# A change to a kernel

A Trainium2 kernel in raw Bass. Each change is traced through the code before it is run; then its result is given, and at the end why.

## The inputs

From the reference program:

~~~python
kernel_name = 'mk_seq_preln_d1_jaxref_r4_1ec1fd'
~~~

The reference program's inputs, by name, type and shape:

~~~text
L0_attn_u: float32 [2, 4096, 256]
L0_attn_W_in: float32 [4640, 256]
L0_attn_conv_w: float32 [4352, 4]
L0_attn_conv_b: float32 [4352]
L0_attn_z_bias: float32 [256]
L0_attn_D: float32 [32]
L0_attn_W_out: float32 [256, 256]
L0_ffn_weight: float32 [256, 256]
L0_ffn_bias: float32 [256]
L0_ffn_delta_w: float32 [256, 8]
L0_ffn_delta_act: float32 [1]
~~~

## The kernel

This version passes the check below. Parts that the changes do not touch are left out, as marked.

~~~python
from contextlib import ExitStack
import concourse.bass as bass
from concourse import mybir
ALU = mybir.AluOpType
ACT = mybir.ActivationFunctionType
F32, F16, BF16, I32 = mybir.dt.float32, mybir.dt.float16, mybir.dt.bfloat16, mybir.dt.int32
AX = mybir.AxisListType
P = 128
D = 256
KT = D // P
NH = 32
HD = D // NH
NS = 64
T = 512
Q = 64
NC = T // Q
NSUB = T // P
NP = NH // 2
TAPS = 4
HALO = 4
QUART = NH // 2 // NSUB
HT = T // 2
HX = P + HALO
QB = 32
NQB = D // QB
EPS = 1e-5
TINY = 1e-30
U_SCALE = 1024.0
W_EXP = 13
EXPONENT = 0x7F800000
MAGIC = 1.5 * 2.0 ** 22
LN2 = 0.6931471805599453
CH_B, CH_C, CH_Z, CH_A = D, D + NH * NS, D + 2 * NH * NS, 2 * D + 2 * NH * NS
PARTS = [(0, 0), (0, 1), (1, 0)]
class Steps:
    def __init__(self, sem, names, lead=0):
        self.sem, self.names, self.lead = sem, names.split(), lead
    def after(self, name, turn):
        return (turn + self.lead) * len(self.names) + self.names.index(name) + 1
    def turns(self, n):
        return (n + self.lead) * len(self.names)
class Dmas:
    def __init__(self, sem):
        self.sem = sem
    def done(self, n):
        return n * 16 + 16
def build(nc, u, w_in, conv_w, conv_b, z_bias, d_skip, w_out, f_w, f_b, f_dw, f_da, constf, constb, out):
    NB, L, _ = u.shape
    BPB = L // T
    NBLK = NB * BPB
    NG = NBLK * NP
    u_v = u.rearrange("b (n p) d -> (b n) p d", p=P)
    out_v = out.rearrange("b (n p) d -> (b n) p d", p=P)
    with ExitStack() as ctx:
        def sb(name, shape, dt=F32):
            return ctx.enter_context(nc.sbuf_tensor(name, shape, dt))
        def sem(name):
            return ctx.enter_context(nc.semaphore(name))
        wpair_d = nc.dram_tensor("wpair_d", [NP + 2, P, 2 * KT * 2 * P], F16).ap()
        par_d = nc.dram_tensor("par_d", [NP + 2, P, 10], F32).ap()
        cs_d = nc.dram_tensor("cs_d", [NBLK, NH, 3, T], BF16).ap()
        ecs_d = nc.dram_tensor("ecs_d", [NBLK, NH, T], F32).ap()
        y_d = nc.dram_tensor("y_d", [NG, P, 2 * Q], F32).ap()
        CF = sb("CF", [P, constf.shape[1]])
        CB = sb("CB", [P, 768], BF16)
# ... lines 66 to 73 left out
        WX = sb("WX", [P, 2, KT, 2, P], F16)
        WZ = sb("WZ", [P, 2, KT, 2, P], F16)
        WA = sb("WA", [P, 2, KT, 2, P], F16)
        PX = sb("PX", [P, 2, 5])
        UZ = sb("UZ", [P, 2])
        UA = sb("UA", [P, 2])
        ZB = sb("ZB", [P, 2])
        DSK = sb("DSK", [P, 2])
        WOT = sb("WOT", [P, 2, D])
        WQT = sb("WQT", [P, KT, 3, D], BF16)
        FBP = sb("FBP", [3, D], BF16)
        UT = [sb(f"UT{e}", [P, KT, 2, HALO + T], F16) for e in range(2)]
        X = [sb(f"X{e}", [P, NSUB, D]) for e in range(2)]
        WDT = [sb(f"WDT{e}", [P, NSUB, NH]) for e in range(2)]
        XS = [sb(f"XS{e}", [P, 2, T]) for e in range(2)]
        GZ = [sb(f"GZ{e}", [P, 2, T]) for e in range(2)]
        D0 = sb("D0", [P, 2 * NP, HD, NC + 1])
        SST = sb("SST", [P, NP, HD])
        POW = sb("POW", [P, 1])
        LNA = [sb("UA_in", [P, D]), sb("XN", [P, D]), sb("STA", [P, 6]), sb("MVA", [P, 2]),
               sb("VEA", [P, 1]), sb("RSTDA", [P, 1])]
        XT = sb("XT", [P, 2, P])
        ZT = sb("ZT", [P, 2, 2, P])
        AB = sb("AB", [NH, 8, P])
        CSP = sb("CSP", [NH, 3, P], BF16)
        DM = sb("DM", [NH, NP, 2])
        UC = sb("UC", [P, D])
        YL = sb("YL", [P, 2, 2, 2, Q])
        ECS = sb("ECS", [P, 2, P])
        GT = sb("GT", [P, 2, P])
        LNC = [sb("XR", [P, D]), sb("XNC", [P, D]), sb("STC", [P, 6]), sb("MVC", [P, 2]),
               sb("VEC", [P, 1]), sb("RSTDC", [P, 1])]
        QX = sb("QX", [P, 2 * D])
        QM = sb("QM", [P, 2 * D])
        QE = sb("QE", [P, 3, 2 * NQB])
        XQ = sb("XQ", [P, D], BF16)
        XQT = sb("XQT", [P, KT, P], BF16)
        OUT = sb("OUT", [P, D])
        WP = [sb(f"WP{e}", [P, 2, KT, 2, P], F16) for e in range(2)]
        PAR = [sb(f"PAR{e}", [P, 2, 5]) for e in range(2)]
        ROWS = [sb(f"ROWS{e}", [12, T], BF16) for e in range(2)]
        ROWM = [sb(f"ROWM{e}", [12, NSUB, 2, Q], BF16) for e in range(2)]
        BC = [sb(f"BC{e}", [P, 2, T]) for e in range(2)]
        XD = [sb(f"XD{e}", [P, NSUB, 80]) for e in range(2)]
        XW = [sb(f"XW{e}", [P, NSUB, 32]) for e in range(2)]
        YSB = [sb(f"YSB{e}", [P, 2 * Q]) for e in range(2)]
        BTK = sb("BTK", [P, NSUB, P])
        TAP = [sb(f"TAP{tile}", [P, T]) for tile in range(2)]
        LM = sb("LM", [P, T])
        MM = sb("MM", [P, T])
        DAT = sb("DAT", [P, HD, NC + 1])
        SC = sb("SC", [P, HD, NC + 1])
        SP = [sb(f"SP{e}", [P, NSUB, 96]) for e in range(2)]
        WR = sb("WR", [P, 2, D])
        CWR = sb("CWR", [P, 2, 5])
        WS = sb("WS", [P, 4, 2])
        WHL = sb("WHL", [P, 2, KT, 2, P], F16)
        WPAR = sb("WPAR", [P, 2, 5])
        WO = sb("WO", [P, 2, D])
        FW = sb("FW", [P, 2 * D])
        FDW = sb("FDW", [P, 2, NQB])
        FDA = sb("FDA", [P, 1])
        FS = sb("FS", [P, 3, 2 * NQB + 1])
        FB = sb("FB", [1, D])
        FBS = sb("FBS", [1, 3, D], BF16)
        FBR = sb("FBR", [1, 2, D])
        ps = [ctx.enter_context(nc.psum_tensor(f"ps{i}", [P, 2, 512], F32)) for i in range(4)]
        psB, psC = ps[0], ps[1]
# ... lines 142 to 153 left out
        ld_u, ld_uc = sem("ld_u"), sem("ld_uc")
        st_w, st_cs, st_out = Dmas(sem("st_w")), Dmas(sem("st_cs")), Dmas(sem("st_out"))
# ... lines 156 to 159 left out
        WP_DMAS, ROW_DMAS, Y_DMAS, CS_DMAS = 2, 3, 6, 2
        zeroed = sem("zeroed")
        w_dve = Steps(sem("w_dve"), "max floor expo scale undo scaled high low cw par", lead=1)
        w_pe = Steps(sem("w_pe"), "transposed")
        o_dve = Steps(sem("o_dve"), "wout amax floor expo inv inv2 step xs clip bits clamp up q wq wq2 wq3 "
                                    "p1 r1 p2 r2 p3 b1 s1 b2 s2 b3")
        o_act = Steps(sem("o_act"), "tanh down up")
        o_pe = Steps(sem("o_pe"), "wout wq")
        h_dve = Steps(sem("h_dve"), "halo")
        a_dve = Steps(sem("a_dve"), "stats aggr eps norm ut_low x20 x10 x00 x21 x11 x01 "
                                    "relu dt cs tail p1 r1 p2 r2 p3 dm d0", lead=1)
        a_act = Steps(sem("a_act"), "ut_high x30 x31 abs z0 z1 ez lz sig e ln wd ecs x_tok wdt", lead=1)
        a_pe = Steps(sem("a_pe"), "ut x a z x_tok wdt d0", lead=1)
        a_pool = Steps(sem("a_pool"), "rstd xs gate", lead=1)
        f_pe = Steps(sem("f_pe"), "b c", lead=2)
        f_act = Steps(sem("f_act"), "b3 b c3 c", lead=2)
        f_dve = Steps(sem("f_dve"), "b1 b c1 c", lead=2)
        f_pool = Steps(sem("f_pool"), "b xd xw c", lead=2)
        b_pe = Steps(sem("b_pe"), "b_tok n scores0 decay scores", lead=2)
        y_pe = Steps(sem("y_pe"), "y", lead=2)
        b_act = Steps(sem("b_act"), "b_tok l", lead=2)
        y_act = Steps(sem("y_act"), "y", lead=2)
        b_dve = Steps(sem("b_dve"), "carry dat scan sp save m", lead=2)
# ... lines 183 to 186 left out
        c_pool = Steps(sem("c_pool"), "yo yd yx gate rstd", lead=1)
        blk = ctx.enter_context(nc.Block())
        WTURNS = NP + 3
        N_CONST = 2 + 1 + 2 + 5 + 4
        def at(i):
            return bass.ds(i, 1)
        def run_blocks(engine, quarter, last, start=None):
            def begin(b, p):
                if start is not None:
                    start(b, p)
            begin(1, 1)
            quarter(0, 0, 0, True, False, True)
            with engine.Fori(1, NSUB) as i:
                quarter(0, i, 0, True, False, False)
            with engine.Fori(0, (NBLK - 2) // 2) as k:
                begin(k * 2 + 2, 0)
                with engine.Fori(0, NSUB) as i:
                    quarter(k * 2 + 1, i, 1, True, True, False)
                begin(k * 2 + 3, 1)
                with engine.Fori(0, NSUB) as i:
                    quarter(k * 2 + 2, i, 0, True, True, False)
            with engine.Fori(0, NSUB) as i:
                quarter(NBLK - 1, i, 1, False, True, False)
            last()
        @blk.sync
        def _(sync):
# ... lines 213 to 232 left out
            def load_rows(base0, base1, turn):
                sync.wait_ge(w_dve.sem, w_dve.turns(turn))
                for tile, rows in enumerate((base0, base1)):
                    sync.dma_start(WR[:, tile, :], w_in[rows]).then_inc(ld_w, 16)
            def load_conv(base0, base1):
                for tile, rows in enumerate((base0, base1)):
                    sync.dma_start(CWR[:, tile, 0:4], conv_w[rows]).then_inc(ld_w, 16)
                    sync.dma_start(CWR[:, tile, 4:5],
                                   conv_b[rows].rearrange("(p a) -> p a", a=1)).then_inc(ld_w, 16)
# ... lines 242 to 255 left out
            for i in range(3):
                sync.dma_start(FBP[i:i + 1, :], FBS[:, i, :]).then_inc(ld_fb, 16)
            sync.wait_ge(st_w.sem, st_w.done(NP * 2))
            sync.dma_start(wpair_d[NP:NP + 2], wpair_d[0:2]).then_inc(st_w.sem, 16)
            sync.dma_start(par_d[NP:NP + 2], par_d[0:2]).then_inc(st_w.sem, 16)
            sync.wait_ge(st_w.sem, st_w.done(NP * 2 + 2))
            def load_weights(e, s, g):
                sync.wait_ge(f_pe.sem, f_pe.after("c", g - 2))
                sync.dma_start(WP[e][:, :, :, :, :].rearrange("p t k a m -> p (t k a m)"),
                               wpair_d[s]).then_inc(ld_wp[e], 16)
                sync.wait_ge(f_dve.sem, f_dve.after("c", g - 2))
                sync.dma_start(PAR[e][:, :, :].rearrange("p a b -> p (a b)"), par_d[s]).then_inc(ld_wp[e], 16)
            def load_rows_of(e, g):
                sync.wait_ge(b_pe.sem, b_pe.after("decay", g - 2))
                rows = cs_d.rearrange("n h a t -> (n h) a t")[bass.ds(g * 2, 2)]
                sync.dma_start(ROWS[e][6:12, :], rows.rearrange("h a t -> (h a) t")).then_inc(ld_rows[e], 16)
                for half in range(2):
                    sync.dma_start(ROWM[e][half * 3:half * 3 + 3, :, :, :],
                                   rows.rearrange("h a (s c l) -> c a s h l", s=NSUB, c=2)[half]
                                   ).then_inc(ld_rows[e], 16)
            def store_y(e, g):
                sync.wait_ge(y_act.sem, y_act.after("y", g))
                sync.dma_start(y_d[g], YSB[e][:, :]).then_inc(st_y[e].sem, 16)
            def load_a(t):
                sync.wait_ge(a_dve.sem, a_dve.after("norm", t - 1))
                sync.dma_start(LNA[0][:, :], u_v[t % (NBLK * NSUB)]).then_inc(ld_u, 16)
            def store_sums(b, i, t):
                cols = bass.ds(i * P, P)
                sync.wait_ge(a_dve.sem, a_dve.after("p3", t))
                sync.dma_start(cs_d[b][:, :, cols], CSP[:, :, :]).then_inc(st_cs.sem, 16)
                sync.wait_ge(a_act.sem, a_act.after("ecs", t))
                sync.dma_start(ecs_d[b][:, cols], AB[:, 6, :]).then_inc(st_cs.sem, 16)
            def load_c(b, i, t):
                for e in range(2):
                    sync.wait_ge(st_y[e].sem, st_y[e].done(b * (NP // 2) + NP // 2))
                sync.wait_ge(c_pool.sem, c_pool.after("gate", t - 1))
                for ct in range(2):
                    pairs = y_d[bass.ds(b * NP + ct * (NP // 2), NP // 2)].rearrange("g (s c q) x -> s c g q x", s=NSUB, c=2)
# ... lines 294 to 298 left out
                sync.wait_ge(c_dve.sem, c_dve.after("res", t - 1))
                sync.dma_start(UC[:, :], u_v[t]).then_inc(ld_uc, 16)
            def store_c(t):
                sync.wait_ge(c_dve.sem, c_dve.after("out", t))
                sync.dma_start(out_v[t], OUT[:, :]).then_inc(st_out.sem, 16)
            def quarter(b, i, p, a, c, first):
                t, j, g = b * NSUB + i, i * QUART, b * NP + i * QUART
                for s in range(QUART):
                    e = s % 2
                    if s == 0:
                        sync.wait_ge(st_cs.sem, st_cs.done((b + 1) * (NSUB * CS_DMAS)))
                    load_rows_of(e, g + s)
                    if s == 1 and a:
# ... lines 312 to 327 left out
            def last():
                store_y(0, NG - 2)
                store_y(1, NG - 1)
# ... lines 331 to 334 left out
            for e in range(2):
                sync.wait_ge(ld_wp[e], (NG // 2 + 1) * (WP_DMAS * 16))
            sync.wait_ge(st_out.sem, st_out.done(NBLK * NSUB))
        def norm_stats(dve, steps, turn, buffers):
            src, _, st, mv, ve, _ = buffers
            nc.vector.bn_stats(st[:, :], src[:, :]).then_inc(steps.sem, 1)
            dve.wait_ge(steps.sem, steps.after("stats", turn))
            nc.vector.memset(ve[:, :], EPS)
            nc.vector.bn_aggr(mv[:, :], st[:, :]).then_inc(steps.sem, 1)
            dve.wait_ge(steps.sem, steps.after("aggr", turn))
            nc.vector.tensor_tensor(ve[:, :], ve[:, :], mv[:, 1:2], ALU.add).then_inc(steps.sem, 1)
        def norm_apply(dve, steps, turn, buffers, root):
            src, dst, _, mv, _, rstd = buffers
            dve.wait_ge(root.sem, root.after("rstd", turn))
            nc.vector.tensor_scalar(dst[:, :], src[:, :], mv[:, 0:1], rstd[:, :], ALU.subtract, ALU.mult
                                    ).then_inc(steps.sem, 1)
        def quantise(dve, steps, turn, src, n, down):
            def then(ins, name):
                ins.then_inc(steps.sem, 1)
                dve.wait_ge(steps.sem, steps.after(name, turn))
            q, m = QX[:, 0:n * QB], QM[:, 0:n * QB]
            e, inv, step = QE[:, 0, 0:n], QE[:, 1, 0:n], QE[:, 2, 0:n]
            def blocks(ap):
                return ap.rearrange("p (n q) -> p n q", q=QB)
# ... lines 359 to 375 left out
        def conv_taps(dve, steps, turn, tap, par, dst, names):
            for k, name in zip(reversed(range(len(names))), names):
                nc.vector.scalar_tensor_tensor(dst, tap(k), par[:, k:k + 1], dst,
                                               ALU.mult, ALU.add).then_inc(steps.sem, 1)
                if k:
                    dve.wait_ge(steps.sem, steps.after(name, turn))
        def halves(ap):
            return ap.rearrange("p (h t) -> p h t", h=2)
        def pair_tap(ps_tile):
            return lambda k: ps_tile[:, :, k + 1:k + 1 + HT]
        def x_tap(ct):
            return lambda k: psX[:, ct * HX + k + 1:ct * HX + k + 1 + P]
        @blk.vector
        def _(dve):
# ... lines 390 to 397 left out
            def prepare(turn, loads, dst, undo, par):
                def then(ins, name):
                    ins.then_inc(w_dve.sem, 1)
                    dve.wait_ge(w_dve.sem, w_dve.after(name, turn))
                dve.wait_ge(ld_w, loads)
# ... lines 403 to 423 left out
            with dve.Fori(0, NP) as j:
                dve.wait_ge(st_w.sem, st_w.done(j * 2))
                prepare(j, j * 96 + 96, WHL, WS[:, 2, :], WPAR)
            prepare(NP, NP * 96 + 96, WX, WS[:, 2, :], PX)
            prepare(NP + 1, NP * 96 + 96 + 32, WZ, UZ[:, :], None)
            prepare(NP + 2, NP * 96 + 96 + 48, WA, UA[:, :], None)
            def then(ins, name):
                ins.then_inc(o_dve.sem, 1)
                dve.wait_ge(o_dve.sem, o_dve.after(name, 0))
            dve.wait_ge(ld_const, N_CONST * 16)
# ... lines 434 to 446 left out
            then(v.tensor_copy(WQT[:, :, 0, :], t), "p1")
            then(v.tensor_tensor(r, t, WQT[:, :, 0, :], ALU.subtract), "r1")
            then(v.tensor_copy(WQT[:, :, 1, :], r), "p2")
            then(v.tensor_tensor(r, r, WQT[:, :, 1, :], ALU.subtract), "r2")
            then(v.tensor_copy(WQT[:, :, 2, :], r), "p3")
# ... lines 452 to 459 left out
            def conv_b(e, g):
                dve.wait_ge(f_pool.sem, f_pool.after("b", g))
                conv_taps(dve, f_dve, g, pair_tap(psB), PAR[e][:, 0, :], halves(BC[e][:, 0, :]), ("b1", "b"))
            def conv_c(e, g):
                dve.wait_ge(f_pool.sem, f_pool.after("c", g))
                conv_taps(dve, f_dve, g, pair_tap(psC), PAR[e][:, 1, :], halves(BC[e][:, 1, :]), ("c1", "c"))
            def back(e, slot, d_slot, g):
                def after(name):
                    dve.wait_ge(b_dve.sem, b_dve.after(name, g))
                v.tensor_scalar(DAT[:, :, 0], SST[:, slot, :], keep[:, at(g)], None, ALU.mult).then_inc(b_dve.sem, 1)
                dve.wait_ge(b_pe.sem, b_pe.after("n", g))
                for h in range(2):
# ... lines 472 to 489 left out
            def halo(b, p):
                dve.wait_ge(a_dve.sem, a_dve.after("ut_low", b * NSUB - 1))
                dve.wait_ge(f_pe.sem, f_pe.after("c", b * NP - NP - 1))
                v.tensor_scalar(UT[p][:, :, :, 0:HALO], UT[1 - p][:, :, :, T:T + HALO], keep[:, at(b * NP)], None,
                                ALU.mult).then_inc(h_dve.sem, 1)
            def a_then(t):
                def then(ins, name):
                    ins.then_inc(a_dve.sem, 1)
                    dve.wait_ge(a_dve.sem, a_dve.after(name, t))
                return then
            def a_stats(t):
                dve.wait_ge(ld_u, t * 16 + 16)
                norm_stats(dve, a_dve, t, LNA)
            def a_low(p, i, t):
                dve.wait_ge(a_pe.sem, a_pe.after("ut", t))
                dve.wait_ge(a_act.sem, a_act.after("ut_high", t))
                cols = bass.ds(i * P + HALO, P)
                v.scalar_tensor_tensor(UT[p][:, :, 1, cols], psU.rearrange("p (k t) -> p k t", k=KT), U_SCALE,
                                       UT[p][:, :, 0, cols], ALU.mult, ALU.subtract).then_inc(a_dve.sem, 1)
            def a_conv(t):
                dve.wait_ge(a_act.sem, a_act.after("abs", t))
                for ct in range(2):
                    conv_taps(dve, a_dve, t, x_tap(ct), PX[:, ct, :], XT[:, ct, :],
                              (f"x2{ct}", f"x1{ct}", f"x0{ct}"))
            def a_sums(t):
                then = a_then(t)
                dve.wait_ge(a_pe.sem, a_pe.after("a", t))
                dve.wait_ge(a_act.sem, a_act.after("ln", t))
                then(v.tensor_scalar(AB[:, 0, :], psA, UA[0:NH, 0:1], 0.0, ALU.mult, ALU.max), "relu")
                then(v.scalar_tensor_tensor(AB[:, 4, :], AB[:, 0, :], -1.0, AB[:, 3, :],
                                            ALU.mult, ALU.subtract), "dt")
                then(v.tensor_tensor_scan(AB[:, 5, :], csreset, AB[:, 4, :], 0.0, ALU.mult, ALU.add), "cs")
                cs = AB[:, 5, :].rearrange("h (c l) -> h c l", l=Q)
                v.tensor_tensor(AB[:, 7, :].rearrange("h (c l) -> h c l", l=Q),
                                cs[:, :, Q - 1:Q].broadcast_to([NH, 2, Q]), cs,
                                ALU.subtract).then_inc(a_dve.sem, 1)
                dve.wait_ge(st_cs.sem, st_cs.done(t * CS_DMAS))
                then(v.tensor_copy(CSP[:, 0, :], AB[:, 5, :]), "p1")
                then(v.tensor_tensor(AB[:, 2, :], AB[:, 5, :], CSP[:, 0, :], ALU.subtract), "r1")
                then(v.tensor_copy(CSP[:, 1, :], AB[:, 2, :]), "p2")
                then(v.tensor_tensor(AB[:, 3, :], AB[:, 2, :], CSP[:, 1, :], ALU.subtract), "r2")
                v.tensor_copy(CSP[:, 2, :], AB[:, 3, :]).then_inc(a_dve.sem, 1)
            def a_chunks(t):
                dve.wait_ge(a_act.sem, a_act.after("ecs", t))
                ends = AB[:, 6, :].rearrange("h (a c l) -> h a c l", a=1, l=Q)[:, :, :, Q - 1]
                v.tensor_tensor(DM[:, :, :], ends.broadcast_to([NH, NP, 2]),
                                maskj.unsqueeze(2).broadcast_to([NH, NP, 2]), ALU.mult
                                ).then_inc(a_dve.sem, 1)
            def a_d0(p, i, t):
                dve.wait_ge(a_pe.sem, a_pe.after("d0", t))
                d = psD0.rearrange("n (j a c) -> n j a c", a=1, c=2)
                chunks = bass.ds(i * 2 + 1, 2)
# ... lines 542 to 546 left out
                else:
                    i = v.tensor_scalar(D0[:, 1:NP + 1, :, chunks], d.broadcast_to([P, NP, HD, 2]),
                                        1.0, None, ALU.mult)
                i.then_inc(a_dve.sem, 1)
            def c_res(t):
                dve.wait_ge(ld_uc, t * 16 + 16)
                dve.wait_ge(c_pe.sem, c_pe.after("proj", t))
                v.tensor_tensor(LNC[0][:, :], psO, UC[:, :], ALU.add).then_inc(c_dve.sem, 1)
                dve.wait_ge(c_dve.sem, c_dve.after("res", t))
                norm_stats(dve, c_dve, t, LNC)
            def c_quant(t):
                norm_apply(dve, c_dve, t, LNC, c_pool)
                dve.wait_ge(c_dve.sem, c_dve.after("norm", t))
                quantise(dve, c_dve, t, LNC[1][:, :], NQB, FS[:, 2, 2 * NQB:2 * NQB + 1])
                v.tensor_tensor(XQ[:, :].rearrange("p (n q) -> p n q", q=QB),
                                QX[:, 0:D].rearrange("p (n q) -> p n q", q=QB),
                                QE[:, 2, 0:NQB].unsqueeze(2).broadcast_to([P, NQB, QB]), ALU.mult
                                ).then_inc(c_dve.sem, 1)
            def c_out(t):
                dve.wait_ge(c_pe.sem, c_pe.after("ffn", t))
                dve.wait_ge(st_out.sem, st_out.done(t))
                v.tensor_tensor(OUT[:, :], psO, LNC[0][:, :], ALU.add).then_inc(c_dve.sem, 1)
            def quarter(b, i, p, a, c, first):
# ... lines 570 to 612 left out
        def _(pool):
            g_ = nc.gpsimd
            pool.wait_ge(ld_const, N_CONST * 16)
            g_.memset(POW[:], -0.5).then_inc(zeroed, 1)
            pool.sem_inc(f_pool.sem, f_pool.turns(0))
            pool.sem_inc(a_pool.sem, a_pool.turns(0))
            pool.sem_inc(c_pool.sem, c_pool.turns(0))
            def add_tap(e, tile, g):
                name = "bc"[tile]
                pool.wait_ge(f_act.sem, f_act.after(name, g))
                g_.tensor_tensor(BC[e][:, tile, :], BC[e][:, tile, :], TAP[tile][:, :], ALU.add
                                 ).then_inc(f_pool.sem, 1)
            def operands(e, p, j, g):
                pool.wait_ge(y_pe.sem, y_pe.after("y", g - 2))
                for half in range(2):
                    rows = slice(half * Q, (half + 1) * Q)
                    xd = XD[e][rows, :, :].rearrange("p s (h x) -> p s h x", h=2)
                    i = g_.tensor_copy(xd[:, :, :, half * 16:half * 16 + HD],
                                       X[p][rows, :, bass.ds(j * 16, 16)].rearrange("p s (h q) -> p s h q", q=HD))
                i.then_inc(f_pool.sem, 1)
                for half in range(2):
                    rows = slice(half * Q, (half + 1) * Q)
                    i = g_.tensor_tensor(
                        XW[e][rows, :, half * 16:half * 16 + 16].rearrange("p s (h q) -> p s h q", q=HD),
                        X[p][rows, :, bass.ds(j * 16, 16)].rearrange("p s (h q) -> p s h q", q=HD),
                        WDT[p][rows, :, bass.ds(j * 2, 2)].unsqueeze(3).broadcast_to([Q, NSUB, 2, HD]), ALU.mult)
                i.then_inc(f_pool.sem, 1)
            def root(waits, dst, steps, t):
                pool.wait_ge(waits.sem, waits.after("eps", t))
                g_.tensor_tensor(dst[5][:, :], dst[4][:, :], POW[:, :], ALU.pow).then_inc(steps.sem, 1)
            def a_gate(p, i, t):
                cols = bass.ds(i * P, P)
                pool.wait_ge(a_dve.sem, a_dve.after("x01", t))
                g_.tensor_tensor(XS[p][:, :, cols], XT[:, :, :], DSK[:, :].unsqueeze(2).broadcast_to([P, 2, P]),
                                 ALU.mult).then_inc(a_pool.sem, 1)
                pool.wait_ge(a_act.sem, a_act.after("sig", t))
                g_.tensor_tensor(GZ[p][:, :, cols], ZT[:, 0, :, :], ZT[:, 1, :, :], ALU.mult
                                 ).then_inc(a_pool.sem, 1)
            def c_gate(p, i, t):
                def then(ins, name):
                    ins.then_inc(c_pool.sem, 1)
                    pool.wait_ge(c_pool.sem, c_pool.after(name, t))
                y = GT[:, :, :].rearrange("p a (c l) -> p (a c) l", l=Q)
                yl = YL[:, :, :, :, :].rearrange("p a c w l -> p (a c) w l")
                cols = bass.ds(i * P, P)
                pool.wait_ge(ld_y, (t + 1) * (Y_DMAS * 16))
                pool.wait_ge(c_pe.sem, c_pe.after("proj", t - 1))
                then(g_.tensor_tensor(y, yl[:, :, 1, :], ECS[:, :, :].rearrange("p a (c l) -> p (a c) l", l=Q),
                                      ALU.mult), "yo")
                then(g_.tensor_tensor(y, y, yl[:, :, 0, :], ALU.add), "yd")
                then(g_.tensor_tensor(GT[:, :, :], GT[:, :, :], XS[p][:, :, cols], ALU.add), "yx")
                g_.tensor_tensor(GT[:, :, :], GT[:, :, :], GZ[p][:, :, cols], ALU.mult
                                 ).then_inc(c_pool.sem, 1)
            def quarter(b, i, p, a, c, first):
                t, j, g = b * NSUB + i, i * QUART, b * NP + i * QUART
                ta, tc = t + NSUB, t - NSUB
                for s in range(QUART):
                    if s == 0:
                        pool.wait_ge(a_act.sem, a_act.after("wdt", b * NSUB + (NSUB - 1)))
                    add_tap(s % 2, 0, g + s)
                    pool.wait_ge(f_pool.sem, f_pool.after("b", g + s))
                    operands(s % 2, p, j + s, g + s)
                    pool.wait_ge(f_pool.sem, f_pool.after("xw", g + s))
                    if s == 0 and a:
                        root(a_dve, LNA, a_pool, ta)
                    add_tap(s % 2, 1, g + s)
                    if s == 2 and c:
                        c_gate(1 - p, i, tc)
                    if s == 2 and c:
                        root(c_dve, LNC, c_pool, tc)
                    if s == 3 and a:
                        a_gate(1 - p, i, ta)
            with pool.Fori(0, NSUB) as i:
                root(a_dve, LNA, a_pool, i)
                a_gate(0, i, i)
            run_blocks(pool, quarter, lambda: None)
            with pool.Fori(0, NSUB) as i:
                c_gate(1, i, i + (NBLK - 1) * NSUB)
                root(c_dve, LNC, c_pool, i + (NBLK - 1) * NSUB)
        @blk.scalar
        def _(act):
            a_ = nc.scalar
            act.wait_ge(ld_const, N_CONST * 16)
            a_.activation(FS[:, 0, 0:2 * NQB], FDW[:, :, :].rearrange("p a b -> p (a b)"), ACT.Tanh, scale=4.0)
# ... lines 697 to 706 left out
            def conv_begin(tap, par, dst):
                return a_.activation(dst, tap(3), ACT.Identity, bias=par[:, 4:5], scale=par[:, 3:4])
            def conv_start(e, g, tile):
                name, t, steps, used = (("b", psB, b_pe, "scores"), ("c", psC, y_pe, "y"))[tile]
                act.wait_ge(steps.sem, steps.after(used, g - 2))
                act.wait_ge(f_pe.sem, f_pe.after(name, g))
                conv_begin(pair_tap(t), PAR[e][:, tile, :], halves(BC[e][:, tile, :])).then_inc(f_act.sem, 1)
                act.wait_ge(f_pool.sem, f_pool.after(name, g - 1))
                a_.activation(halves(TAP[tile][:, :]), pair_tap(t)(2), ACT.Copy, scale=PAR[e][:, tile, 2:3]
                              ).then_inc(f_act.sem, 1)
            def b_tokens(g):
                act.wait_ge(b_pe.sem, b_pe.after("b_tok", g))
                a_.activation(BTK[:, :, :].rearrange("p s c -> p (s c)"), psT, ACT.Copy).then_inc(b_act.sem, 1)
            def decays(g):
                act.wait_ge(b_pe.sem, b_pe.after("decay", g))
                act.wait_ge(b_dve.sem, b_dve.after("m", g - 1))
                a_.activation(LM[:, :], psT, ACT.Exp).then_inc(b_act.sem, 1)
            def outputs(e, h, g):
                act.wait_ge(y_pe.sem, y_pe.after("y", g))
                act.wait_ge(st_y[e].sem, st_y[e].done(h))
                a_.activation(YSB[e][:, :], psS[:, 0:P], ACT.Copy).then_inc(y_act.sem, 1)
            def a_high(p, i, t):
                act.wait_ge(a_pe.sem, a_pe.after("ut", t))
                a_.activation(UT[p][:, :, 0, bass.ds(i * P + HALO, P)], psU.rearrange("p (k t) -> p k t", k=KT),
                              ACT.Copy, scale=U_SCALE).then_inc(a_act.sem, 1)
            def a_begin(t):
                act.wait_ge(a_pool.sem, a_pool.after("gate", t - 1))
                act.wait_ge(a_pe.sem, a_pe.after("a", t))
                for ct in range(2):
                    conv_begin(x_tap(ct), PX[:, ct, :], XT[:, ct, :]).then_inc(a_act.sem, 1)
                a_.activation(AB[:, 1, :], psA, ACT.Abs, scale=UA[0:NH, 0:1]).then_inc(a_act.sem, 1)
                act.wait_ge(a_pe.sem, a_pe.after("z", t))
                for ct in range(2):
                    a_.activation(ZT[:, 0, ct, :], psZ[:, ct * P:(ct + 1) * P], ACT.Identity, bias=ZB[:, ct:ct + 1],
                                  scale=UZ[:, ct:ct + 1]).then_inc(a_act.sem, 1)
            def a_exps(t):
                def then(ins, name):
                    ins.then_inc(a_act.sem, 1)
                    act.wait_ge(a_act.sem, a_act.after(name, t))
                act.wait_ge(a_act.sem, a_act.after("z1", t))
                then(a_.activation(ZT[:, 1, :, :], ZT[:, 0, :, :], ACT.Exp, scale=-1.0), "ez")
                then(a_.activation(ZT[:, 1, :, :], ZT[:, 1, :, :], ACT.Ln, bias=1.0), "lz")
                a_.activation(ZT[:, 1, :, :], ZT[:, 1, :, :], ACT.Exp, scale=-1.0).then_inc(a_act.sem, 1)
                then(a_.activation(AB[:, 2, :], AB[:, 1, :], ACT.Exp, scale=-1.0), "e")
                a_.activation(AB[:, 3, :], AB[:, 2, :], ACT.Ln, bias=1.0).then_inc(a_act.sem, 1)
            def a_decays(t):
                act.wait_ge(a_dve.sem, a_dve.after("tail", t))
                a_.activation(AB[:, 1, :], AB[:, 7, :], ACT.Exp).then_inc(a_act.sem, 1)
                act.wait_ge(st_cs.sem, st_cs.done(t * CS_DMAS))
                a_.activation(AB[:, 6, :], AB[:, 5, :], ACT.Exp).then_inc(a_act.sem, 1)
            def a_tokens(p, i, t):
                act.wait_ge(a_pe.sem, a_pe.after("wdt", t))
                a_.activation(X[p][:, bass.ds(i, 1), :], psZ.unsqueeze(1), ACT.Copy).then_inc(a_act.sem, 1)
                a_.activation(WDT[p][:, bass.ds(i, 1), :], psW.unsqueeze(1), ACT.Copy).then_inc(a_act.sem, 1)
            def c_tokens(t):
                act.wait_ge(c_pe.sem, c_pe.after("xqt", t))
                a_.activation(XQT[:, :, :].rearrange("p k t -> p (k t)"), psQ, ACT.Copy).then_inc(c_act.sem, 1)
# ... lines 764 to 786 left out
                    if s == 3 and c:
                        c_tokens(tc)
            with act.Fori(0, NSUB) as i:
                a_high(0, i, i)
                a_begin(i)
                a_exps(i)
                a_decays(i)
                a_tokens(0, i, i)
            def last():
                b_tokens(NG - 1)
                outputs(0, NG // 2 - 1, NG - 2)
                decays(NG - 1)
                outputs(1, NG // 2 - 1, NG - 1)
            run_blocks(act, quarter, last)
            with act.Fori(0, NSUB) as i:
                c_tokens(i + (NBLK - 1) * NSUB)
        @blk.tensor
        def _(pe):
            mm = nc.tensor.matmul
            pe.wait_ge(ld_const, N_CONST * 16)
            def transpose(dst, src, idt=None):
                k = src.shape[0]
                return nc.tensor.transpose(dst, src, (ident if idt is None else idt)[0:k, 0:k])
            def transpose_rows(turn):
                pe.wait_ge(w_dve.sem, w_dve.after("scaled", turn))
                for tile in range(2):
                    for k in range(KT):
                        o = (tile * KT + k) * P
                        i = transpose(ps[0][:, 0, o:o + P], QX[:, o:o + P])
                i.then_inc(w_pe.sem, 1)
# ... lines 817 to 835 left out
            pe.wait_ge(ld_fb, 48)
            pe.wait_ge(o_dve.sem, o_dve.after("b3", 0))
            def products(dst, w, utp, cols):
                n = 0
                for k in range(KT):
                    for wp, up in PARTS:
                        i = mm(dst, w[:, k, wp, :], utp[:, k, up, cols], start=n == 0, stop=n == KT * len(PARTS) - 1)
                        n += 1
                return i
            def project(ps_tile, w, p):
                for half in range(2):
                    i = products(ps_tile[:, half, 0:HALO + HT], w, UT[p], slice(half * HT, half * HT + HALO + HT))
                return i
            def project_b(e, p, h, g):
                pe.wait_ge(ld_wp[e], (h + 1) * (WP_DMAS * 16))
                pe.wait_ge(f_dve.sem, f_dve.after("b", g - 1))
                project(psB, WP[e][:, 0], p).then_inc(f_pe.sem, 1)
            def project_c(e, p, g):
                pe.wait_ge(f_dve.sem, f_dve.after("c", g - 1))
                project(psC, WP[e][:, 1], p).then_inc(f_pe.sem, 1)
            def scores(e, h):
                for sub in range(NSUB):
                    for half in range(2):
                        t = sub * P + half * Q
                        o = (sub * 2 + h) * Q
                        i = mm(psS[half * Q:(half + 1) * Q, o:o + Q], BC[e][h * NS:(h + 1) * NS, 0, t:t + Q],
                               BC[e][h * NS:(h + 1) * NS, 1, t:t + Q], start=True, stop=True)
                return i
            def outputs(e, g):
                pe.wait_ge(y_act.sem, y_act.after("y", g - 1))
                pe.wait_ge(b_dve.sem, b_dve.after("m", g))
                for sub in range(NSUB):
                    for half in range(2):
                        t = sub * P + half * Q
                        mm(psS[sub * 32:(sub + 1) * 32, Q:2 * Q], SP[e][:, sub, half * 32:(half + 1) * 32],
                           BC[e][:, 1, t:t + Q], start=half == 0, stop=half == 1)
                for sub in range(NSUB):
                    for hh in range(2):
                        i = mm(psS[sub * 32:(sub + 1) * 32, 0:Q], XD[e][:, sub, hh * 32:(hh + 1) * 32],
                               MM[:, (sub * 2 + hh) * Q:(sub * 2 + hh + 1) * Q], start=hh == 0, stop=hh == 1)
                i.then_inc(y_pe.sem, 1)
            def tokens(e, g):
                pe.wait_ge(f_dve.sem, f_dve.after("b", g))
                pe.wait_ge(b_act.sem, b_act.after("l", g - 1))
                for sub in range(NSUB):
                    i = transpose(psT[:, sub * P:(sub + 1) * P], BC[e][:, 0, sub * P:(sub + 1) * P])
                i.then_inc(b_pe.sem, 1)
            def states(e, g):
                pe.wait_ge(f_pool.sem, f_pool.after("xw", g))
                pe.wait_ge(b_dve.sem, b_dve.after("dat", g - 1))
                pe.wait_ge(b_act.sem, b_act.after("b_tok", g))
                for sub in range(NSUB):
                    i = mm(psN[:, sub * 32:(sub + 1) * 32], BTK[:, sub, :], XW[e][:, sub, :], start=True, stop=True)
                i.then_inc(b_pe.sem, 1)
            def scores_and_decays(e, h, g):
                pe.wait_ge(f_dve.sem, f_dve.after("c", g))
                pe.wait_ge(y_act.sem, y_act.after("y", g - 1))
                scores(e, 0).then_inc(b_pe.sem, 1)
                pe.wait_ge(ld_rows[e], (h + 1) * (ROW_DMAS * 16))
                mm(psT, identb, negmask, start=True, stop=False, skip_group_check=True)
                for sub in range(NSUB):
                    if sub == NSUB - 1:
                        pe.wait_ge(b_pe.sem, b_pe.after("scores0", g))
                    i = mm(psT[:, sub * P:(sub + 1) * P], ROWS[e][:, sub * P:(sub + 1) * P],
                           ROWM[e][:, sub, :, :].rearrange("r h l -> r (h l)"), start=False,
                           stop=sub == NSUB - 1, skip_group_check=True)
                i.then_inc(b_pe.sem, 1)
                scores(e, 1).then_inc(b_pe.sem, 1)
            def a_transpose(t):
                pe.wait_ge(a_dve.sem, a_dve.after("norm", t))
                for k in range(KT):
                    i = transpose(psU[:, k * P:(k + 1) * P], LNA[1][:, k * P:(k + 1) * P])
                i.then_inc(a_pe.sem, 1)
            def a_project(p, i, t, g):
                pe.wait_ge(a_act.sem, a_act.after("ut_high", t))
                pe.wait_ge(a_dve.sem, a_dve.after("ut_low", t))
                for ct in range(2):
                    x = products(psX[:, ct * HX:(ct + 1) * HX], WX[:, ct], UT[p], bass.ds(i * P, HX))
                x.then_inc(a_pe.sem, 1)
                products(psA, WA[:, 0, :, :, 0:NH], UT[p], bass.ds(i * P + HALO, P)).then_inc(a_pe.sem, 1)
                if g is None:
                    pe.wait_ge(a_act.sem, a_act.after("wdt", t - 1))
                else:
                    pe.wait_ge(b_act.sem, b_act.after("l", g))
# ... lines 920 to 922 left out
            def a_tokens(t):
                pe.wait_ge(a_dve.sem, a_dve.after("x01", t))
                pe.wait_ge(a_act.sem, a_act.after("wd", t))
                for ct in range(2):
                    i = transpose(psZ[:, ct * P:(ct + 1) * P], XT[:, ct, :])
                i.then_inc(a_pe.sem, 1)
                transpose(psW, AB[:, 1, :]).then_inc(a_pe.sem, 1)
            def a_chunks(t):
                pe.wait_ge(a_dve.sem, a_dve.after("dm", t))
                mm(psD0, selh, DM[:, :, :].rearrange("h j c -> h (j c)"), start=True, stop=True
                   ).then_inc(a_pe.sem, 1)
            def c_project(t):
                pe.wait_ge(c_dve.sem, c_dve.after("out", t - 1))
                pe.wait_ge(c_pool.sem, c_pool.after("gate", t))
                for ct in range(2):
                    i = mm(psO, GT[:, ct, :], WOT[:, ct, :], start=ct == 0, stop=ct == 1)
                i.then_inc(c_pe.sem, 1)
            def c_transpose(t):
                pe.wait_ge(c_act.sem, c_act.after("xqt", t - 1))
                pe.wait_ge(c_dve.sem, c_dve.after("xq", t))
                for k in range(KT):
                    i = transpose(psQ[:, k * P:(k + 1) * P], XQ[:, k * P:(k + 1) * P], identb)
                i.then_inc(c_pe.sem, 1)
            def c_linear(t):
                pe.wait_ge(c_act.sem, c_act.after("xqt", t))
                mm(psO, onesb, FBP[:, :], start=True, stop=False)
                for k in range(KT):
                    for part in range(3):
                        i = mm(psO, XQT[:, k, :], WQT[:, k, part, :], start=False,
                               stop=k == KT - 1 and part == 2)
                i.then_inc(c_pe.sem, 1)
            def quarter(b, i, p, a, c, first):
                t, g, h = b * NSUB + i, b * NP + i * QUART, b * (NP // 2) + i * (QUART // 2)
                ta, tc = t + NSUB, t - NSUB
                def freed0():
                    last_a = ta - 1 if a else NBLK * NSUB - 1
                    pe.wait_ge(a_act.sem, a_act.after("wdt", last_a))
                    pe.wait_ge(a_dve.sem, a_dve.after("d0", last_a))
                    if c:
                        pe.wait_ge(c_act.sem, c_act.after("xqt", tc - 1))
                        pe.wait_ge(c_dve.sem, c_dve.after("out", tc - 1))
                def late1():
                    if a:
                        a_project(1 - p, i, ta, g)
                def freed2():
                    if a:
                        pe.wait_ge(a_act.sem, a_act.after("z1", ta))
                def late2():
                    if c:
                        pe.wait_ge(b_dve.sem, b_dve.after("dat", g + 1))
                        c_project(tc)
                def freed3():
                    if c:
                        pe.wait_ge(c_dve.sem, c_dve.after("res", tc))
                def late3():
                    pe.wait_ge(b_act.sem, b_act.after("l", g + 2))
                    if c:
                        c_transpose(tc)
                    if a:
                        a_tokens(ta)
                    pe.wait_ge(b_dve.sem, b_dve.after("dat", g + 2))
                    if a:
                        a_chunks(ta)
                    if c:
                        c_linear(tc)
                freed = (freed0, lambda: None, freed2, freed3)
                late = (lambda: None, late1, late2, late3)
                for s in range(QUART):
                    e, hs = s % 2, h + s // 2
                    if not (first and s == 0):
                        freed[s]()
                        tokens(1 - e, g + s - 1)
                    project_b(e, p, hs, g + s)
                    if not (first and s == 0):
                        states(1 - e, g + s - 1)
                    if not (first and s < 2):
                        outputs(e, g + s - 2)
                    if s == 1 and a:
                        a_transpose(ta)
                    if not (first and s == 0):
                        scores_and_decays(1 - e, hs - 1 + e, g + s - 1)
                    project_c(e, p, g + s)
                    late[s]()
            def last():
                pe.wait_ge(c_act.sem, c_act.after("xqt", (NBLK - 1) * NSUB - 1))
                pe.wait_ge(c_dve.sem, c_dve.after("out", (NBLK - 1) * NSUB - 1))
                tokens(1, NG - 1)
                states(1, NG - 1)
                outputs(0, NG - 2)
                scores_and_decays(1, NG // 2 - 1, NG - 1)
                outputs(1, NG - 1)
            with pe.Fori(0, NSUB) as i:
                a_transpose(i)
                a_project(0, i, i, None)
                a_tokens(i)
                a_chunks(i)
            run_blocks(pe, quarter, last)
            with pe.Fori(0, NSUB) as i:
# ... lines 1021 to 1023 left out
_INS = ["L0_attn_u", "L0_attn_W_in", "L0_attn_conv_w", "L0_attn_conv_b", "L0_attn_z_bias", "L0_attn_D",
# ... lines 1025 to 1046 left out
def kernel(**inputs):
# ... lines 1048 to 1053 left out
    def give(name, a):
        arrays[name] = a
        args.append(nc.dram_tensor(name, a.shape, mybir.dt.from_np(a.dtype), kind="ExternalInput").ap())
# ... lines 1057 to 1062 left out
    out = nc.dram_tensor("out_0", [n_batch, length, D], F32, kind="ExternalOutput").ap()
# ... lines 1064 to 1067 left out
~~~

## The check

Each version is built for the chip and then run in the instruction-level simulator with its race detector on. The run must end, and the outputs must be finite and agree with the reference within bounds. A version can fail by a data race, a semaphore race, a deadlock, NaN or inf, wrong values, a read of memory that it has not written, or a refusal by the build. The simulator fills memory that was never written with NaN and refuses most reads of bytes that still belong to an earlier tile. The race detector takes semaphore waits and drains, with what follows from them, as order. Queue order serves between TensorE's matmuls and transposes, except in the row-tile case below; on another engine it does not order a compute instruction's write after an earlier compute instruction's read, whatever the distance. It also counts as data races, when nothing orders them, two engines on one PSUM bank and 32-partition quadrant, reads included; two matmuls from different row tiles of one tiling mode into one bank and quadrant; and two Pool instructions in which different Q7 cores both read or both write the same 16 partitions, the cores being counted from each operand's start partition. A wait on an engine's compute instruction covers its earlier compute instructions. Most reads of SBUF or PSUM bytes last written under another tensor's name are refused, padding included.

## Change 1, to the kernel above

~~~diff
--- before.py
+++ after.py
@@ -90,6 +90,7 @@
         D0 = sb("D0", [P, 2 * NP, HD, NC + 1])
         SST = sb("SST", [P, NP, HD])
         POW = sb("POW", [P, 1])
+        SPARE = sb("SPARE", [P, 1])
         LNA = [sb("UA_in", [P, D]), sb("XN", [P, D]), sb("STA", [P, 6]), sb("MVA", [P, 2]),
                sb("VEA", [P, 1]), sb("RSTDA", [P, 1])]
         XT = sb("XT", [P, 2, P])
@@ -167,10 +168,10 @@
         o_pe = Steps(sem("o_pe"), "wout wq")
         h_dve = Steps(sem("h_dve"), "halo")
         a_dve = Steps(sem("a_dve"), "stats aggr eps norm ut_low x20 x10 x00 x21 x11 x01 "
-                                    "relu dt cs tail p1 r1 p2 r2 p3 dm d0", lead=1)
+                                    "relu dt cs tail dm d0", lead=1)
         a_act = Steps(sem("a_act"), "ut_high x30 x31 abs z0 z1 ez lz sig e ln wd ecs x_tok wdt", lead=1)
         a_pe = Steps(sem("a_pe"), "ut x a z x_tok wdt d0", lead=1)
-        a_pool = Steps(sem("a_pool"), "rstd xs gate", lead=1)
+        a_pool = Steps(sem("a_pool"), "rstd p1 r1 p2 r2 p3 xs gate", lead=1)
         f_pe = Steps(sem("f_pe"), "b c", lead=2)
         f_act = Steps(sem("f_act"), "b3 b c3 c", lead=2)
         f_dve = Steps(sem("f_dve"), "b1 b c1 c", lead=2)
@@ -277,11 +278,12 @@
                 sync.wait_ge(y_act.sem, y_act.after("y", g))
                 sync.dma_start(y_d[g], YSB[e][:, :]).then_inc(st_y[e].sem, 16)
             def load_a(t):
+                src = u_v[t % (NBLK * NSUB)]
                 sync.wait_ge(a_dve.sem, a_dve.after("norm", t - 1))
-                sync.dma_start(LNA[0][:, :], u_v[t % (NBLK * NSUB)]).then_inc(ld_u, 16)
+                sync.dma_start(LNA[0][:, :], src).then_inc(ld_u, 16)
             def store_sums(b, i, t):
                 cols = bass.ds(i * P, P)
-                sync.wait_ge(a_dve.sem, a_dve.after("p3", t))
+                sync.wait_ge(a_pool.sem, a_pool.after("p3", t))
                 sync.dma_start(cs_d[b][:, :, cols], CSP[:, :, :]).then_inc(st_cs.sem, 16)
                 sync.wait_ge(a_act.sem, a_act.after("ecs", t))
                 sync.dma_start(ecs_d[b][:, cols], AB[:, 6, :]).then_inc(st_cs.sem, 16)
@@ -523,12 +525,6 @@
                 v.tensor_tensor(AB[:, 7, :].rearrange("h (c l) -> h c l", l=Q),
                                 cs[:, :, Q - 1:Q].broadcast_to([NH, 2, Q]), cs,
                                 ALU.subtract).then_inc(a_dve.sem, 1)
-                dve.wait_ge(st_cs.sem, st_cs.done(t * CS_DMAS))
-                then(v.tensor_copy(CSP[:, 0, :], AB[:, 5, :]), "p1")
-                then(v.tensor_tensor(AB[:, 2, :], AB[:, 5, :], CSP[:, 0, :], ALU.subtract), "r1")
-                then(v.tensor_copy(CSP[:, 1, :], AB[:, 2, :]), "p2")
-                then(v.tensor_tensor(AB[:, 3, :], AB[:, 2, :], CSP[:, 1, :], ALU.subtract), "r2")
-                v.tensor_copy(CSP[:, 2, :], AB[:, 3, :]).then_inc(a_dve.sem, 1)
             def a_chunks(t):
                 dve.wait_ge(a_act.sem, a_act.after("ecs", t))
                 ends = AB[:, 6, :].rearrange("h (a c l) -> h a c l", a=1, l=Q)[:, :, :, Q - 1]
@@ -640,12 +636,24 @@
             def root(waits, dst, steps, t):
                 pool.wait_ge(waits.sem, waits.after("eps", t))
                 g_.tensor_tensor(dst[5][:, :], dst[4][:, :], POW[:, :], ALU.pow).then_inc(steps.sem, 1)
+            def a_parts(t):
+                def then(ins, name):
+                    ins.then_inc(a_pool.sem, 1)
+                    pool.wait_ge(a_pool.sem, a_pool.after(name, t))
+                pool.wait_ge(a_dve.sem, a_dve.after("cs", t))
+                pool.wait_ge(st_cs.sem, st_cs.done(t * CS_DMAS))
+                then(g_.tensor_copy(CSP[:, 0, :], AB[:, 5, :]), "p1")
+                then(g_.tensor_tensor(AB[:, 2, :], AB[:, 5, :], CSP[:, 0, :], ALU.subtract), "r1")
+                then(g_.tensor_copy(CSP[:, 1, :], AB[:, 2, :]), "p2")
+                then(g_.tensor_tensor(AB[:, 3, :], AB[:, 2, :], CSP[:, 1, :], ALU.subtract), "r2")
+                then(g_.tensor_copy(CSP[:, 2, :], AB[:, 3, :]), "p3")
             def a_gate(p, i, t):
                 cols = bass.ds(i * P, P)
                 pool.wait_ge(a_dve.sem, a_dve.after("x01", t))
+                pool.wait_ge(a_act.sem, a_act.after("sig", t))
+                g_.memset(SPARE[:], 0.0)
                 g_.tensor_tensor(XS[p][:, :, cols], XT[:, :, :], DSK[:, :].unsqueeze(2).broadcast_to([P, 2, P]),
                                  ALU.mult).then_inc(a_pool.sem, 1)
-                pool.wait_ge(a_act.sem, a_act.after("sig", t))
                 g_.tensor_tensor(GZ[p][:, :, cols], ZT[:, 0, :, :], ZT[:, 1, :, :], ALU.mult
                                  ).then_inc(a_pool.sem, 1)
             def c_gate(p, i, t):
@@ -670,6 +678,9 @@
                     if s == 0:
                         pool.wait_ge(a_act.sem, a_act.after("wdt", b * NSUB + (NSUB - 1)))
                     add_tap(s % 2, 0, g + s)
+                    if s == 2 and c:
+                        c_gate(1 - p, i, tc)
+                        pool.wait_ge(c_pool.sem, c_pool.after("gate", tc))
                     pool.wait_ge(f_pool.sem, f_pool.after("b", g + s))
                     operands(s % 2, p, j + s, g + s)
                     pool.wait_ge(f_pool.sem, f_pool.after("xw", g + s))
@@ -677,13 +688,14 @@
                         root(a_dve, LNA, a_pool, ta)
                     add_tap(s % 2, 1, g + s)
                     if s == 2 and c:
-                        c_gate(1 - p, i, tc)
-                    if s == 2 and c:
                         root(c_dve, LNC, c_pool, tc)
+                    if s == 2 and a:
+                        a_parts(ta)
                     if s == 3 and a:
                         a_gate(1 - p, i, ta)
             with pool.Fori(0, NSUB) as i:
                 root(a_dve, LNA, a_pool, i)
+                a_parts(i)
                 a_gate(0, i, i)
             run_blocks(pool, quarter, lambda: None)
             with pool.Fori(0, NSUB) as i:
@@ -793,8 +805,8 @@
                 a_decays(i)
                 a_tokens(0, i, i)
             def last():
+                outputs(0, NG // 2 - 1, NG - 2)
                 b_tokens(NG - 1)
-                outputs(0, NG // 2 - 1, NG - 2)
                 decays(NG - 1)
                 outputs(1, NG // 2 - 1, NG - 1)
             run_blocks(act, quarter, last)
@@ -842,8 +854,10 @@
                         i = mm(dst, w[:, k, wp, :], utp[:, k, up, cols], start=n == 0, stop=n == KT * len(PARTS) - 1)
                         n += 1
                 return i
-            def project(ps_tile, w, p):
+            def project(ps_tile, w, p, middle=None):
                 for half in range(2):
+                    if half and middle is not None:
+                        middle()
                     i = products(ps_tile[:, half, 0:HALO + HT], w, UT[p], slice(half * HT, half * HT + HALO + HT))
                 return i
             def project_b(e, p, h, g):
@@ -852,7 +866,8 @@
                 project(psB, WP[e][:, 0], p).then_inc(f_pe.sem, 1)
             def project_c(e, p, g):
                 pe.wait_ge(f_dve.sem, f_dve.after("c", g - 1))
-                project(psC, WP[e][:, 1], p).then_inc(f_pe.sem, 1)
+                project(psC, WP[e][:, 1], p,
+                        lambda: pe.wait_ge(y_act.sem, y_act.after("y", g - 2))).then_inc(f_pe.sem, 1)
             def scores(e, h):
                 for sub in range(NSUB):
                     for half in range(2):
@@ -888,8 +903,6 @@
                     i = mm(psN[:, sub * 32:(sub + 1) * 32], BTK[:, sub, :], XW[e][:, sub, :], start=True, stop=True)
                 i.then_inc(b_pe.sem, 1)
             def scores_and_decays(e, h, g):
-                pe.wait_ge(f_dve.sem, f_dve.after("c", g))
-                pe.wait_ge(y_act.sem, y_act.after("y", g - 1))
                 scores(e, 0).then_inc(b_pe.sem, 1)
                 pe.wait_ge(ld_rows[e], (h + 1) * (ROW_DMAS * 16))
                 mm(psT, identb, negmask, start=True, stop=False, skip_group_check=True)
@@ -999,16 +1012,18 @@
                         outputs(e, g + s - 2)
                     if s == 1 and a:
                         a_transpose(ta)
+                    project_c(e, p, g + s)
                     if not (first and s == 0):
                         scores_and_decays(1 - e, hs - 1 + e, g + s - 1)
-                    project_c(e, p, g + s)
                     late[s]()
             def last():
                 pe.wait_ge(c_act.sem, c_act.after("xqt", (NBLK - 1) * NSUB - 1))
                 pe.wait_ge(c_dve.sem, c_dve.after("out", (NBLK - 1) * NSUB - 1))
+                outputs(0, NG - 2)
+                pe.wait_ge(f_dve.sem, f_dve.after("c", NG - 1))
+                pe.wait_ge(y_act.sem, y_act.after("y", NG - 2))
                 tokens(1, NG - 1)
                 states(1, NG - 1)
-                outputs(0, NG - 2)
                 scores_and_decays(1, NG // 2 - 1, NG - 1)
                 outputs(1, NG - 1)
             with pe.Fori(0, NSUB) as i:
~~~

### Trace

1. The diff, hunk by hunk.
 - `SPARE`: new SBUF tensor, [P, 1] F32.
 - `a_dve` loses p1 r1 p2 r2 p3; `a_pool` gains them between rstd and xs.
 - `load_a`: the view expression is named before the wait. `store_sums`: waits on `a_pool` p3 instead of `a_dve` p3.
 - `a_sums`: the five split instructions and a `st_cs` wait leave the Vector engine.
 - `a_parts`: the same five on Pool (AB rows 2, 3, 5; CSP). `a_gate`: the sig wait moves up and a memset of SPARE is added.
 - Pool `quarter`: `c_gate` moves ahead of `operands` in s == 2, with a wait on gate; `a_parts(ta)` is added in s == 2 and in the prologue.
 - Scalar `last`: `outputs` goes before `b_tokens`.
 - `project` gains a `middle` hook; `project_c` waits there on `y_act`; `scores_and_decays` loses two waits; `project_c` moves ahead of it; PE `last` is reordered and gains both waits.

2. Semaphore counts. `a_pool` now has 8 names and lead 1, so `turns(0)` is 8, which `pool.sem_inc(a_pool.sem, a_pool.turns(0))` supplies. For t = 0, rstd is 9, p1 to p3 are 10 to 14, xs 15, gate 16. Program order in the prologue is root, a_parts, a_gate; in a quarter it is root at s == 0, a_parts at s == 2, a_gate at s == 3. That matches the name order, one increment each. `a_dve` drops to 15 names: relu, dt, cs, tail, dm, d0 still increment in that order. The only printed wait on the moved names of `a_dve` was in `store_sums`, and it is changed.

3. Does Pool overwrite AB rows 2 and 3 while others read them? Row 2 is read by the Scalar `ln`, row 3 by the Vector `dt`. `a_sums` waits on ln before relu, and `a_parts` waits on `a_dve.after("cs", t)`, which covers dt. Both reads are over. In the other direction, Scalar `e` and `ln` of t + 1 rewrite rows 2 and 3 only after `act.wait_ge(a_pool.sem, a_pool.after("gate", t - 1))` in `a_begin`; gate of t follows p3 of t. Closed on both sides.

4. Row 5: cs of t + 1 on the Vector engine must follow Pool's reads (p1, r1) and also the Vector engine's own `tail` read, since the removed waits used to cover that one. DVE waits on ln of t + 1, which follows the gate of t (Pool's reads) and Scalar `wd` of t, itself behind `a_dve.after("tail", t)`. Both are ordered without the removed waits.

5. CSP: Pool's p1 waits `st_cs.done(t * CS_DMAS)`, at t = 1 a value of 48, so both stores of turn 0 must have landed in full. The stores of turn t cannot be issued before p3 of t, so no later increment can fill the count early. Scalar row 6 keeps its own wait.

6. Inside `a_parts` each instruction is followed by a wait on its own step. The Trainium skill's GPSIMD page says consecutive Pool instructions are no barrier between Q7 cores; here all operands are [32, ...] from partition 0, so cores 0 and 1 work on their own partitions, and the waits exist in any case. Operands are SBUF only, fp32 and bf16 copies and subtracts.

7. SPARE's memset has no increment and no reader. Successive memsets start at partition 0, use the same cores, and have Pool waits on later increments between them. Four bytes per partition is small growth. Waiting for sig earlier only advances a wait that stood one instruction later.

8. Could the earlier `c_gate` deadlock? It now blocks `operands(g + 2)` until `ld_y` is met. PE needs gate(tc) in `late2` at step 2, before `states(g + 2)` in step 3 is the first user of xw(g + 2). PE work before `late2` needs xw only to g + 1. So `load_c` could not already depend on xw(g + 2), or the former order would have closed a cycle too. BC's b tap for g + 2 is issued before `c_gate`, so `f_dve` b(g + 2) can proceed. No cycle. XS and GZ of 1 - p are read by `c_gate`, then overwritten by `a_gate` at s == 3, after the added wait on gate.

9. Could `a_parts(ta)` at s == 2 deadlock? It needs cs(ta): a_pe `a` from `late1` of step 1, and ln(ta). None of those waits in the printed functions needs Pool's s == 3 work. The place of `a_sums` in the Vector `quarter` and of `a_exps` in the Scalar one is left out; if cs stood behind `conv_b` of g + 3 there would be a cycle, but no printed line puts it there.

10. PE reorder. At step s, `scores_and_decays` is of turn g + s - 1 and used to wait on f_dve c(g + s - 1) and y_act y(g + s - 2). `project_c(e, p, g + s)` waits on `f_dve.after("c", g - 1)`, its g being g + s, and in the middle on y(g + s - 2): the same two values. At s = 0 of the first block, y(-2) is (-2 + 2) + 1 = 1, while `outputs` at g = 0 already needs 2 as its initial value. At s = 1 of the first block it is y(-1) = 2. Both open.

11. Does the middle wait stall against the Scalar engine? y(g + s - 2) needs PE `outputs` of that turn, issued just before `project_c`. In the former order PE waited on that same value before the decay and before `project_c`, so the Scalar `outputs` cannot stand behind either. The wait has no new predecessor except the first half of the projection.

12. psC hazards: the reads of turn g - 1 by Scalar and Vector all lie behind f_dve c(g - 1), because Vector's taps wait on `f_pool` c, which follows `f_act` c. The wait still precedes the first half. Score writes into psS from row tile 0 must follow row tile 1 of the turn before: the y wait covers `outputs`, hence those earlier matmuls. The skill's PSUM page warns of row tiles in one bank; the remaining scores0 wait is untouched. psT: `states` waits on b_tok before the decay matmul, unchanged. Where the other PSUM names lie is left out, but moving `project_c` earlier drops no `dat` or `l` wait, since `scores_and_decays` held none.

13. `last`: PE does outputs(NG - 2), then waits c(NG - 1) and y(NG - 2), then tokens. Scalar does outputs(NG - 2) first, then b_tokens, matching. With Scalar's former order this would be a cycle; the swap removes it. m(NG - 2) depends on scores already issued in the final quarter, and c(NG - 1) on its `project_c`, so neither needs tokens(NG - 1).

14. Weighing: no printed line leaves an access unordered, no count is off, and no cycle is shown. The riskiest new access is Pool's write of AB rows 2 and 3, closed by the wait on cs in front and by `a_pool.after("gate", t - 1)` in `a_begin` behind. The residual doubt is the unseen place of `a_sums` relative to Pool's s == 2. The forecast is a pass.

Verdict before the run: it passes the check (chance of passing: 77 in 100).

### Result

The version passed the check.

## Why change 1 passed

A near version failed with a data race:

~~~text
RaceCondition: Single-core race (core 0)
READ(POW) without proper synchronization with prior op WRITE(POW) which is Pool instruction #13, but this READ is only synchronized with Pool instructions through #12.
Prior Instruction I-3890 :  PL Memset wait:S[a_act]>=R[Pool_tmp_3887] out=[dt.float32@POW_set:[[1, 128], [1, 1]]] mode=Const constant=3204448256 
Current Instruction I-3849 :  PL TensorTensor wait:S[a_dve]>=R[Pool_tmp_3846] out=[dt.float32@RSTDA_set:[[1, 128], [1, 1]]] in=[dt.float32@VEA_set:[[1, 128], [1, 1]], dt.float32@POW_set:[[1, 128], [1, 1]]] op=AluOpType.pow  update:S[a_pool]++1
~~~

From that version to this one:

~~~diff
--- before.py
+++ after.py
@@ -91,4 +91,5 @@
         SST = sb("SST", [P, NP, HD])
         POW = sb("POW", [P, 1])
+        SPARE = sb("SPARE", [P, 1])
         LNA = [sb("UA_in", [P, D]), sb("XN", [P, D]), sb("STA", [P, 6]), sb("MVA", [P, 2]),
                sb("VEA", [P, 1]), sb("RSTDA", [P, 1])]
@@ -651,5 +652,5 @@
                 pool.wait_ge(a_dve.sem, a_dve.after("x01", t))
                 pool.wait_ge(a_act.sem, a_act.after("sig", t))
-                g_.memset(POW[:], -0.5)
+                g_.memset(SPARE[:], 0.0)
                 g_.tensor_tensor(XS[p][:, :, cols], XT[:, :, :], DSK[:, :].unsqueeze(2).broadcast_to([P, 2, P]),
                                  ALU.mult).then_inc(a_pool.sem, 1)
~~~

The change could most easily have broken at the memset added to `a_gate`. It carries no increment, and on Pool only a semaphore wait or a drain counts as order (the check's rule).

The near version had `g_.memset(POW[:], -0.5)` there. Its message names the pair: memset I-3890, constant 3204448256 (the bits of -0.5), and I-3849, the `pow` in `root` that reads POW and writes RSTDA. `root` comes before `a_gate` in the prologue loop, so the reader is likely the next trip's. It waits only for `eps` on `a_dve`. The last own-engine wait before the memset is the one on p3, so the read is likely ordered through p3 (#12) and not through the memset (#13). A wait for xs would have covered the memset, but none stands before that `root`.

This version writes `g_.memset(SPARE[:], 0.0)`. Nothing reads SPARE, and POW is written once, before the loops, by the memset that increments `zeroed`. Successive SPARE memsets are ordered too: `a_parts` of turn 1 waits for p1 at 18, above xs of turn 0 at 15, which follows the first memset.

The near version rewrites the same value, so harm on a chip is doubtful; not run.

The trace in hindsight. The forecast was right. Step 7 decided it: the memset "has no increment and no reader", and Pool waits stand between successive memsets.

Step 2 is false in "`a_dve` drops to 15 names": the list had 22 and loses 5, leaving 17. Its "only printed wait" is also too narrow: `a_sums` waited on p1, r1, p2 and r2 of `a_dve` through `then`, in lines that the diff removes.

Step 8 is false in "or the former order would have closed a cycle too": formerly `operands` of g + 2 came before `c_gate`, so a direct dependence of `ld_y` on xw(g + 2) would have closed no cycle there. The pass settles for the simulator that none exists.

Step 9 rested on the left-out place of `a_sums`, and step 8 on the partly left-out `load_c`; the pass settles both as free of deadlock in the simulator.

To carry over. When a compute instruction without an increment is added on Pool, check whether any later instruction reads or writes its output, and whether a wait before that one covers a Pool compute instruction issued after the new write (between two Pool instructions a drain serves too); check the new write against earlier reads and writes of those bytes as well.
